# Routed-expert tile loop: the split of the down-projection weights into high and low parts moves one tile later on ScalarE and VectorE

A Trainium2 kernel in raw Bass, reviewed for correctness before it was run.

## The reference

~~~python
import numpy as np
import jax
import jax.numpy as jnp
def _softmax(x, axis=-1):
    return jax.nn.softmax(x, axis=axis)
def _gelu(x):
    return jax.nn.gelu(x, approximate=True)
def _silu(x):
    return jax.nn.silu(x)
def _sigmoid(x):
    return jax.nn.sigmoid(x)
def _layernorm(x, axis=-1, eps=1e-05):
    m = jnp.mean(x, axis=axis, keepdims=True)
    v = jnp.var(x, axis=axis, keepdims=True)
    return (x - m) / jnp.sqrt(v + eps)
def _scatter_add(tgt, idx, src, axis=0):
    return tgt.at[idx].add(src)
def _segment_sum(src, seg, n):
    return jax.ops.segment_sum(src, seg, n)
kernel_name = 'mk_hybrid_d1_jaxref_r8_27fb6d'
def setup_inputs(seed: int=0):
    np.random.seed(seed)
    _w = jnp.asarray
    def _L0_attn_a_setup():
        import jax, jax.numpy as jnp
        import numpy as np
        HID = 512
        NH = 128
        HD = 64
        DIN = NH * HD
        G = 8
        N = 128
        K = 4
        CS = 32
        EPS = 1e-05
        GROUP_SIZE = DIN // G
        CONV_DIM = DIN + 2 * G * N
        PROJ = DIN + CONV_DIM + NH
        def segment_sum(x):
            k = x.shape[-1]
            xe = jnp.broadcast_to(x[..., None], x.shape + (k,))
            xe = jnp.where(jnp.tril(jnp.ones((k, k), bool), -1), xe, 0.0)
            s = jnp.cumsum(xe, axis=-2)
            return jnp.where(jnp.tril(jnp.ones((k, k), bool), 0), s, -jnp.inf)
        key = jax.random.key(seed)
        ks = jax.random.split(key, 9)
        std = 0.02
        return {'hidden_states': jax.random.normal(ks[0], (2, 256, HID), jnp.float32), 'in_proj_w': jax.random.normal(ks[1], (PROJ, HID), jnp.float32) * std, 'conv_w': jax.random.normal(ks[2], (CONV_DIM, 1, K), jnp.float32) * 0.1, 'conv_b': jax.random.normal(ks[3], (CONV_DIM,), jnp.float32) * 0.01, 'dt_bias': jax.random.uniform(ks[4], (NH,), jnp.float32, -4.0, -2.0), 'A_log': jnp.log(jax.random.uniform(ks[5], (NH,), jnp.float32, 1.0, 16.0)), 'D': jnp.ones((NH,), jnp.float32), 'norm_w': jnp.ones((DIN,), jnp.float32), 'out_proj_w': jax.random.normal(ks[8], (HID, DIN), jnp.float32) * std}
    _L0_attn_a_in = _L0_attn_a_setup()
    def _L0_attn_b_setup():
        import jax, jax.numpy as jnp
        import numpy as np
        BLOCK_H = 32
        BLOCK_W = 32
        N_FEAT = 512
        K_FEAT = 512
        key = jax.random.key(seed)
        k1, k2, k3 = jax.random.split(key, 3)
        data = jax.random.normal(k1, (4, 128, K_FEAT), dtype=jnp.float32)
        weight = jax.random.normal(k2, (N_FEAT, K_FEAT), dtype=jnp.float32) * 0.02
        nb, kb = (N_FEAT // BLOCK_H, K_FEAT // BLOCK_W)
        block_pattern = jax.random.randint(k3, (nb, kb), 0, 2, dtype=jnp.int32)
        mask = jnp.repeat(jnp.repeat(block_pattern, BLOCK_H, axis=0), BLOCK_W, axis=1)
        return {'data': data, 'weight': weight, 'mask': mask}
    _L0_attn_b_in = _L0_attn_b_setup()
    def _L0_ffn_setup():
        import jax, jax.numpy as jnp
        import numpy as np
        HIDDEN = 512
        MOE_INTER = 128
        SHARED_INTER = 512
        NUM_EXPERTS = 16
        TOP_K = 2
        def _moe_forward(x, gate_w, w_gate_up, w_down, shared_w_gate_up, shared_w_down):
            orig_shape = x.shape
            x2 = x.reshape(-1, orig_shape[-1])
            gu_s = x2 @ shared_w_gate_up.T
            g_s, u_s = jnp.split(gu_s, 2, axis=-1)
            shared_out = jax.nn.silu(g_s) * u_s @ shared_w_down.T
            logits = x2 @ gate_w.T
            probs = jax.nn.softmax(logits, axis=-1)
            topk_vals, topk_idx = jax.lax.top_k(probs, TOP_K)
            topk_vals = topk_vals / jnp.sum(topk_vals, axis=-1, keepdims=True)
            combine = jnp.sum(jax.nn.one_hot(topk_idx, NUM_EXPERTS, dtype=x2.dtype) * topk_vals[..., None], axis=1)
            gu = jnp.einsum('th,eih->eti', x2, w_gate_up)
            g, u = jnp.split(gu, 2, axis=-1)
            act = jax.nn.silu(g) * u
            out_e = jnp.einsum('eti,ehi->eth', act, w_down)
            moe_out = jnp.einsum('eth,te->th', out_e, combine)
            return (moe_out + shared_out).reshape(orig_shape)
        key = jax.random.key(seed)
        ks = jax.random.split(key, 6)
        s = 0.02
        hidden_states = jax.random.normal(ks[0], (2, 256, HIDDEN), dtype=jnp.float32)
        gate_w = jax.random.normal(ks[1], (NUM_EXPERTS, HIDDEN), dtype=jnp.float32) * s
        w_gate_up = jax.random.normal(ks[2], (NUM_EXPERTS, 2 * MOE_INTER, HIDDEN), dtype=jnp.float32) * s
        w_down = jax.random.normal(ks[3], (NUM_EXPERTS, HIDDEN, MOE_INTER), dtype=jnp.float32) * s
        shared_w_gate_up = jax.random.normal(ks[4], (2 * SHARED_INTER, HIDDEN), dtype=jnp.float32) * s
        shared_w_down = jax.random.normal(ks[5], (HIDDEN, SHARED_INTER), dtype=jnp.float32) * s
        return {'hidden_states': hidden_states, 'gate_w': gate_w, 'w_gate_up': w_gate_up, 'w_down': w_down, 'shared_w_gate_up': shared_w_gate_up, 'shared_w_down': shared_w_down}
    _L0_ffn_in = _L0_ffn_setup()
    _d = {'L0_attn_a_hidden_states': _L0_attn_a_in['hidden_states'], 'L0_attn_a_in_proj_w': _L0_attn_a_in['in_proj_w'], 'L0_attn_a_conv_w': _L0_attn_a_in['conv_w'], 'L0_attn_a_conv_b': _L0_attn_a_in['conv_b'], 'L0_attn_a_dt_bias': _L0_attn_a_in['dt_bias'], 'L0_attn_a_A_log': _L0_attn_a_in['A_log'], 'L0_attn_a_D': _L0_attn_a_in['D'], 'L0_attn_a_norm_w': _L0_attn_a_in['norm_w'], 'L0_attn_a_out_proj_w': _L0_attn_a_in['out_proj_w'], 'L0_attn_b_weight': _L0_attn_b_in['weight'], 'L0_attn_b_mask': _L0_attn_b_in['mask'], 'L0_ffn_gate_w': _L0_ffn_in['gate_w'], 'L0_ffn_w_gate_up': _L0_ffn_in['w_gate_up'], 'L0_ffn_w_down': _L0_ffn_in['w_down'], 'L0_ffn_shared_w_gate_up': _L0_ffn_in['shared_w_gate_up'], 'L0_ffn_shared_w_down': _L0_ffn_in['shared_w_down']}
    _x0 = _d['L0_attn_a_hidden_states']
    _d['L0_attn_a_hidden_states'] = jax.random.normal(jax.random.fold_in(jax.random.key(seed), 1), (2, 512, 512), dtype=_x0.dtype)
    del _x0
    return _d
def reference(L0_attn_a_hidden_states, L0_attn_a_in_proj_w, L0_attn_a_conv_w, L0_attn_a_conv_b, L0_attn_a_dt_bias, L0_attn_a_A_log, L0_attn_a_D, L0_attn_a_norm_w, L0_attn_a_out_proj_w, L0_attn_b_weight, L0_attn_b_mask, L0_ffn_gate_w, L0_ffn_w_gate_up, L0_ffn_w_down, L0_ffn_shared_w_gate_up, L0_ffn_shared_w_down):
    def _L0_attn_a_ref(hidden_states, in_proj_w, conv_w, conv_b, dt_bias, A_log, D, norm_w, out_proj_w):
        import jax, jax.numpy as jnp
        import numpy as np
        HID = 512
        NH = 128
        HD = 64
        DIN = NH * HD
        G = 8
        N = 128
        K = 4
        CS = 32
        EPS = 1e-05
        GROUP_SIZE = DIN // G
        CONV_DIM = DIN + 2 * G * N
        PROJ = DIN + CONV_DIM + NH
        def segment_sum(x):
            k = x.shape[-1]
            xe = jnp.broadcast_to(x[..., None], x.shape + (k,))
            xe = jnp.where(jnp.tril(jnp.ones((k, k), bool), -1), xe, 0.0)
            s = jnp.cumsum(xe, axis=-2)
            return jnp.where(jnp.tril(jnp.ones((k, k), bool), 0), s, -jnp.inf)
        b, l, _ = hidden_states.shape
        zxbcdt = hidden_states @ in_proj_w.T
        gate = zxbcdt[..., :DIN]
        xBC = zxbcdt[..., DIN:DIN + CONV_DIM]
        dt = zxbcdt[..., DIN + CONV_DIM:]
        conv = jax.lax.conv_general_dilated(jnp.transpose(xBC, (0, 2, 1)), conv_w, (1,), [(K - 1, 0)], feature_group_count=CONV_DIM, dimension_numbers=('NCH', 'OIH', 'NCH'))
        xBC = jax.nn.silu(jnp.transpose(conv + conv_b[None, :, None], (0, 2, 1)))
        x = xBC[..., :DIN].reshape(b, l, NH, HD)
        B = xBC[..., DIN:DIN + G * N].reshape(b, l, G, N)
        C = xBC[..., DIN + G * N:].reshape(b, l, G, N)
        B = jnp.repeat(B, NH // G, axis=2)
        C = jnp.repeat(C, NH // G, axis=2)
        A = -jnp.exp(A_log)
        dt = jax.nn.softplus(dt + dt_bias)
        pad = (CS - l % CS) % CS
        def padl(t):
            return jnp.pad(t, [(0, 0), (0, pad)] + [(0, 0)] * (t.ndim - 2))
        D_res = D[None, None, :, None] * padl(x)
        xs = x * dt[..., None]
        Adt = A[None, None, :] * dt
        nc = (l + pad) // CS
        def chunk(t):
            return padl(t).reshape((b, nc, CS) + t.shape[2:])
        xs, B, C = (chunk(xs), chunk(B), chunk(C))
        Ac = jnp.transpose(chunk(Adt), (0, 3, 1, 2))
        A_cumsum = jnp.cumsum(Ac, axis=-1)
        L = jnp.exp(segment_sum(Ac))
        Gm = jnp.einsum('bcihn,bcjhn->bhcij', C, B)
        Y_diag = jnp.einsum('bhcij,bcjhd->bcihd', Gm * L, xs)
        decay_states = jnp.exp(A_cumsum[..., -1:] - A_cumsum)
        states = jnp.einsum('bckhn,bhck,bckhd->bchdn', B, decay_states, xs)
        A_tail = jnp.pad(A_cumsum[..., -1], ((0, 0), (0, 0), (1, 0)))
        decay_chunk = jnp.exp(segment_sum(A_tail))
        states = jnp.concatenate([jnp.zeros_like(states[:, :1]), states], axis=1)
        new_states = jnp.einsum('bhzc,bchdn->bzhdn', decay_chunk, states)
        states = new_states[:, :-1]
        state_decay = jnp.exp(A_cumsum)
        Y_off = jnp.einsum('bckhn,bchdn,bhck->bckhd', C, states, state_decay)
        y = (Y_diag + Y_off).reshape(b, l + pad, NH, HD) + D_res
        y = y[:, :l].reshape(b, l, DIN)
        y = y * jax.nn.silu(gate)
        yg = y.reshape(b, l, G, GROUP_SIZE)
        var = jnp.mean(yg * yg, axis=-1, keepdims=True)
        y = (yg * jax.lax.rsqrt(var + EPS)).reshape(b, l, DIN) * norm_w
        return y @ out_proj_w.T
    def _L0_attn_b_ref(data, weight, mask):
        import jax, jax.numpy as jnp
        import numpy as np
        BLOCK_H = 32
        BLOCK_W = 32
        N_FEAT = 512
        K_FEAT = 512
        N, K = weight.shape
        nb, kb = (N // BLOCK_H, K // BLOCK_W)
        block_mask = mask.reshape(nb, BLOCK_H, kb, BLOCK_W).astype(jnp.float32).sum(axis=(1, 3)) > 0
        elem_mask = jnp.repeat(jnp.repeat(block_mask, BLOCK_H, axis=0), BLOCK_W, axis=1)
        w_masked = weight * elem_mask.astype(weight.dtype)
        out = jnp.einsum('bsk,nk->bsn', data, w_masked)
        return out
    def _L0_ffn_ref(hidden_states, gate_w, w_gate_up, w_down, shared_w_gate_up, shared_w_down):
        import jax, jax.numpy as jnp
        import numpy as np
        HIDDEN = 512
        MOE_INTER = 128
        SHARED_INTER = 512
        NUM_EXPERTS = 16
        TOP_K = 2
        def _moe_forward(x, gate_w, w_gate_up, w_down, shared_w_gate_up, shared_w_down):
            orig_shape = x.shape
            x2 = x.reshape(-1, orig_shape[-1])
            gu_s = x2 @ shared_w_gate_up.T
            g_s, u_s = jnp.split(gu_s, 2, axis=-1)
            shared_out = jax.nn.silu(g_s) * u_s @ shared_w_down.T
            logits = x2 @ gate_w.T
            probs = jax.nn.softmax(logits, axis=-1)
            topk_vals, topk_idx = jax.lax.top_k(probs, TOP_K)
            topk_vals = topk_vals / jnp.sum(topk_vals, axis=-1, keepdims=True)
            combine = jnp.sum(jax.nn.one_hot(topk_idx, NUM_EXPERTS, dtype=x2.dtype) * topk_vals[..., None], axis=1)
            gu = jnp.einsum('th,eih->eti', x2, w_gate_up)
            g, u = jnp.split(gu, 2, axis=-1)
            act = jax.nn.silu(g) * u
            out_e = jnp.einsum('eti,ehi->eth', act, w_down)
            moe_out = jnp.einsum('eth,te->th', out_e, combine)
            return (moe_out + shared_out).reshape(orig_shape)
        return _moe_forward(hidden_states, gate_w, w_gate_up, w_down, shared_w_gate_up, shared_w_down)
    x = L0_attn_a_hidden_states
    x = x + _L0_attn_a_ref(_layernorm(x, axis=-1), L0_attn_a_in_proj_w, L0_attn_a_conv_w, L0_attn_a_conv_b, L0_attn_a_dt_bias, L0_attn_a_A_log, L0_attn_a_D, L0_attn_a_norm_w, L0_attn_a_out_proj_w)
    x = x + _L0_ffn_ref(_layernorm(x, axis=-1), L0_ffn_gate_w, L0_ffn_w_gate_up, L0_ffn_w_down, L0_ffn_shared_w_gate_up, L0_ffn_shared_w_down)
    x = x + _L0_attn_b_ref(_layernorm(x, axis=-1), L0_attn_b_weight, L0_attn_b_mask)
    x = x + _L0_ffn_ref(_layernorm(x, axis=-1), L0_ffn_gate_w, L0_ffn_w_gate_up, L0_ffn_w_down, L0_ffn_shared_w_gate_up, L0_ffn_shared_w_down)
    return x
_drawn_inputs = setup_inputs
def setup_inputs(seed=0):
    import zlib
    import numpy as np
    out = dict(_drawn_inputs(seed))
    spreads = {'L0_attn_a_D': (1.0, 0.2), 'L0_attn_a_norm_w': (1.0, 0.2)}
    factors = {'L0_attn_a_dt_bias': 8.0,
     'L0_attn_a_A_log': 8.0,
     'L0_ffn_gate_w': 3.69,
     'L0_ffn_w_gate_up': 3.447,
     'L0_ffn_w_down': 3.456}
    for name, (base, spread) in spreads.items():
        noise = np.random.default_rng([zlib.crc32(name.encode()), seed]).standard_normal(out[name].shape)
        drawn = base * np.exp(spread * noise) if base else spread * noise
        out[name] = jnp.asarray(drawn.astype(out[name].dtype))
    for name, factor in factors.items():
        out[name] = (out[name] * factor).astype(out[name].dtype)
    return out
~~~

## The kernel before

This version passed the check below.

Parts that the change does not touch are left out, as marked.

~~~python
import concourse.bass as bass
from concourse import mybir
from contextlib import ExitStack
TOK, HID = 1024, 512
BATCH = 2
SEQ = TOK // BATCH
HEADS, HD, STATE, GROUPS = 128, 64, 128, 8
DIN = HEADS * HD
GW = DIN // GROUPS
GH = HEADS // GROUPS
TAPS = 4
EPS = 1e-5
P = 128
TT = TOK // P
CH = SEQ // P
KT = HID // P
XT = GW // P
CONV = 2 + XT
EXPERTS, SHARED = 16, 4
BLOCKS = EXPERTS + SHARED
TILES = 2 * TOK // P + EXPERTS - 1
GU_RING, DN_RING, X_RING, Y_RING, H_RING = 4, 3, 4, 4, 3
LOG1P = (1.0, -0.49999905, 0.33330005, -0.24954559, 0.19678117, -0.15311863, 0.10614265, -0.057064202,
         0.019907162, -0.0032563785)
def hybrid_layer(nc, x_d, wconv_d, wgate_d, wout_d, wdt_d, cpar_d, gpar_d, dtb_d, alog_d,
# ... lines 26 to 28 left out
    ALU = mybir.AluOpType
    ACT = mybir.ActivationFunctionType
    AX = mybir.AxisListType.X
    ctx = ExitStack()
    with ctx:
        def sb(name, shape, dt=f32):
            return ctx.enter_context(nc.sbuf_tensor(name, shape, dt))
        def sem(name):
            return ctx.enter_context(nc.semaphore(name))
        X = sb("X", [P, TT, HID])
        xh = sb("xh", [P, KT, TOK], f32r)
        xl = sb("xl", [P, KT, TOK], f32r)
        NRAW = 4
# ... lines 42 to 48 left out
        BT, CT = quad[:, 0, :], quad[:, 1, :]
        Bt = quad[:, 2, :].rearrange("p (t n) -> p t n", t=TT)
        G = quad[:, 3, :].rearrange("p (t n) -> p t n", t=TT)
        Y = sb("Y", [P, TT, GW])
# ... lines 53 to 55 left out
        S = mem[:, 4352:5120].rearrange("p (u c n) -> p u c n", u=2, c=CH - 1)
        L = [mem[:, 2304 + SEQ * q:2304 + SEQ * q + SEQ] for q in range(4)] + [cv[:, 0, :], cv[:, 1, :]]
        acc = cv[:, 2:4, :]
        E = sb("E", [P, 3, (CH - 1) * P])
# ... lines 60 to 65 left out
        HPW = TT * 4 * GH
# ... lines 67 to 78 left out
        blocks32 = sb("blocks32", [P, P])
        tdn = [mem[:, 4096:4608], mem[:, 4608:5120], spare[:, HID:2 * HID]]
        hpf = hpt[:, :]
        xT = [v.rearrange("p (k n) -> p k n", k=KT) for v in (hpf[:, 0:HID], spare[:, 0:HID])]
# ... lines 83 to 127 left out
        bank = [ctx.enter_context(nc.psum_tensor(f"bank{n}", [P, HID], f32)) for n in range(8)]
        TR, DG, ST, OF = (3, 5), 4, 6, 7
# ... lines 130 to 158 left out
        c_rows = nc.dram_tensor("c_rows", (GROUPS, GH, TOK), f32, kind="Internal").ap()
        e_rows = nc.dram_tensor("e_rows", (GROUPS, GH, TOK), f32, kind="Internal").ap()
        xn_dram = nc.dram_tensor("xn_dram", (TOK, HID), f32, kind="Internal").ap()
        slots_y = nc.dram_tensor("slots_y", (TILES * P, HID), f32, kind="Internal").ap()
# ... lines 163 to 175 left out
        NCONV, NGATE = CONV * BATCH, 2 * TT
        NBIG = NCONV + NGATE + TT
        UNITS = XT * BATCH
        PIECES = CONV + 2 * KT + XT
# ... lines 180 to 200 left out
        LATE = 10
# ... lines 202 to 226 left out
        LR, ER = 8, 3
# ... lines 228 to 255 left out
        tw_in = [sem(f"tw_in{q}") for q in range(GU_RING)]
        td_in = [sem(f"td_in{q}") for q in range(DN_RING)]
        tx_in = [sem(f"tx_in{q}") for q in range(X_RING)]
        ty_out = [sem(f"ty_out{q}") for q in range(Y_RING)]
# ... lines 260 to 262 left out
        tx_mm, tx_ok = sem("tx_mm"), sem("tx_ok")
        td_hi, td_lo, th_hi, th_lo = sem("td_hi"), sem("td_lo"), sem("th_hi"), sem("th_lo")
        tg_mm, tg_th, tg_hg, tg_h = sem("tg_mm"), sem("tg_th"), sem("tg_hg"), sem("tg_h")
        ty_mm, ty_ok, cmb = sem("ty_mm"), sem("ty_ok"), sem("cmb")
        YB = (5, 6)
        DN_BANKS = ((4, 6, 7), (4, 5, 6, 7))
# ... lines 269 to 277 left out
        W_SLOT = [0, 1, 2, 3, 4, 5, 6, 7, 8, 9, 2, 3, 4, 5, 0, 1, 8, 9, 6, 7, 10, 2, 3, 4, 5, 8]
        W_LAST = ([2 * p + 2 for p in range(CONV)] + [NCONV + TT] * KT + [NCONV + 2 * TT] * KT + [NBIG] * XT)
        W_TICK = [0, 0] + [2 * p - 3 for p in range(2, CONV)] + [16, 16, 17, 18, 20, 21, 22, 23] \
# ... lines 281 to 291 left out
        R_SLOT = [p % NRAW for p in range(PIECES)]
        R_COUNT = [R_SLOT.count(n) for n in range(NRAW)]
# ... lines 294 to 301 left out
        EARLY = [ST, OF, DG, 1, 2, 0, OF, DG]
        LATER = [(k - 2) % 3 for k in range(NBIG)]
        BANKS = EARLY + LATER[len(EARLY):]
# ... lines 305 to 323 left out
        TR_ORDER = ["B0", "B1", "G0", "G1"] + [f"x{u}" for u in range(UNITS)]
# ... lines 325 to 343 left out
        T_B, T_G, T_X, A_, B_, C_, D_ = 4, 6, 8, 9, 10, 11, 11
        def unit(u):
            return u // 2, u % 2
        NORM_AT = NCONV + NGATE + 2
# ... lines 348 to 357 left out
        GATES = [(t, b) for t in range(XT // 2) for b in range(BATCH)] \
# ... lines 359 to 369 left out
        PREP = dict(dt=24, scan=27, tokc=29, diff=31, tables=31, decay=12, cend=14)
        TOKENS_AT = 1
        FFN_ORDER = [("gu", 0, 0), ("gu", 1, 0), ("gu", 0, 1), ("gu", 1, 1), ("dn", None, 0), ("dn", None, 1)]
        def hidden_rows(i, j, low):
# ... lines 374 to 376 left out
            return (wl if low else wh)[:, s, :].rearrange("p (a b) -> p a b", a=4)
        def down_rows(tau, low):
            return (al if low else ah)[:, tau % 2, :, :].rearrange("p a b -> p (a b)")
        def hid_rows(tau, low):
            return (wl if low else wh)[:, 10, tau % 2 * P:(tau % 2 + 1) * P]
        def job(run, tau):
            return run * TILES + tau
        def uses(ring, run, tau):
            return run * len(range(tau % ring, TILES, ring)) + tau // ring + 1
        block = ctx.enter_context(nc.Block())
        @block.sync
        def _(sp):
# ... lines 389 to 466 left out
            def tile_gate_up(run, tau):
                if tau >= GU_RING:
                    sp.wait_ge(tg_mm, job(run, tau - GU_RING) + 1)
                elif run:
                    sp.wait_ge(tg_mm, TILES)
                e = sp.value_load(own[0:1, tau:tau + 1], min_val=0, max_val=EXPERTS - 1)
                sp.dma_start(tgu[tau % GU_RING], experts[bass.ds(e, 1), :, 0:2, :].rearrange("e p k n -> p (e k) n")
                             ).then_inc(tw_in[tau % GU_RING], 16)
            def tile_down(run, tau):
                if tau >= DN_RING:
                    sp.wait_ge(td_lo, job(run, tau - DN_RING) + 1)
                elif run:
                    sp.wait_ge(td_lo, TILES)
                e = sp.value_load(own[0:1, tau:tau + 1], min_val=0, max_val=EXPERTS - 1)
                sp.dma_start(tdn[tau % DN_RING], experts[bass.ds(e, 1), :, 2, :].rearrange("e p n -> p (e n)")
                             ).then_inc(td_in[tau % DN_RING], 16)
            def tile_out(run, tau):
                sp.wait_ge(ty_ok, job(run, tau) + 1)
                sp.dma_start(slots_y[tau * P:(tau + 1) * P, :], ybuf[tau % Y_RING]).then_inc(
                    ty_out[tau % Y_RING], 16)
            xnv = xn_dram.rearrange("(t p) h -> p t h", p=P)
            for run in range(2):
# ... lines 489 to 501 left out
                for tau in range(GU_RING):
                    tile_gate_up(run, tau)
                    if tau < DN_RING:
                        tile_down(run, tau)
                for p in range(NRAW):
                    shared_in(second, p)
                for k in range(TILES + 2):
                    if k + GU_RING < TILES:
                        tile_gate_up(run, k + GU_RING)
                    if DN_RING <= k - 1 + DN_RING < TILES:
                        tile_down(run, k - 1 + DN_RING)
                    if k >= 2:
                        tile_out(run, k - 2)
# ... lines 515 to 527 left out
        def _(pool):
# ... lines 529 to 563 left out
            pool.wait_ge(rt_ok, 1)
            pool.tensor_tensor(rl[:, :, :], rraw[:, :, :], rh[:, :, :], ALU.subtract).then_inc(rt_ok, 1)
            def tick(i, k):
                u = k - (D_ + 1)
# ... lines 568 to 599 left out
                for p in range(PIECES - XT):
                    if W_TICK[p] == k:
                        now(pool, w_hi, i, p + 1)
                        inc(pool.tensor_tensor(wl[:, W_SLOT[p], :], raw[:, R_SLOT[p], :],
                                               wh[:, W_SLOT[p], :], ALU.subtract), w_lo)
                if k - T_G in (1, 2):
                    b = k - T_G - 1
# ... lines 607 to 625 left out
            def w_part(i, p):
                now(pool, f_hi, i, p + 1)
                inc(pool.tensor_tensor(wl[:, p, :], raw[:, p % NRAW, :], wh[:, p, :], ALU.subtract), f_lo)
            def t_gather(run, tau):
                if tau >= X_RING:
                    pool.wait_ge(tx_mm, job(run, tau - X_RING) + 1)
                elif run:
                    pool.wait_ge(tx_mm, TILES)
                pool.indirect_dma_start(cv[:, tau % X_RING, :], None, xn_dram,
                                        bass.IndirectOffsetOnAxis(ap=toks[:, tau:tau + 1], axis=0),
# ... lines 636 to 640 left out
            for run in range(2):
# ... lines 642 to 646 left out
                pool.wait_ge(xn_out, 32 * (run + 1))
                for tau in range(TILES):
                    t_gather(run, tau)
                    if tau in (6, 8, 10, 12):
# ... lines 651 to 657 left out
                    if run == 0 and tau in (18, 19, 20, 21):
                        kt = tau - 18
                        pool.wait_ge(sp_hi, kt + 1)
                        pool.tensor_tensor(wl[:, 6 + kt, :], wsp[:, kt, :], wh[:, 6 + kt, :],
                                           ALU.subtract).then_inc(sp_lo, 1)
                    if tau in (26, 28):
                        w_part(second, NRAW + tau // 2 - 13)
                for q in range(Y_RING):
                    pool.wait_ge(ty_out[q], 16 * uses(Y_RING, run, max(n for n in range(TILES) if n % Y_RING == q)))
                for t in range(TT):
                    for c in range(2):
                        pool.indirect_dma_start(
                            back(c, t), None, slots_y,
                            bass.IndirectOffsetOnAxis(ap=slot[:, c * TT + t:c * TT + t + 1], axis=0),
                            bounds_check=TILES * P - 1).then_inc(ga_in[t], 16)
        @block.scalar
        def _(act):
# ... lines 675 to 685 left out
            def rows_norm(n, t):
# ... lines 687 to 689 left out
                if n == 2 and t == 1:
                    act.wait_ge(tx_mm, TILES)
                dst = xn_row(t) if n % 2 else cv[:, t % 4, :]
                nc.scalar.activation(dst, X[:, t, :], ACT.Identity, scale=rs8[:, t:t + 1],
# ... lines 694 to 920 left out
            def hidden_hi(i, j):
                now(act, f_h, i, j + 1)
                if i % 2:
                    act.wait_ge(ty_mm, job(i // 2, TILES))
                before(act, dn_mm, i, TT)
                inc(nc.scalar.activation(hidden_rows(i, j, 0), gt[:, j % 2, :].rearrange("p (a b) -> p a b", a=4),
                                         ACT.Copy), a_hi)
            def t_rows_evac(run, tau):
                act.wait_ge(tx_mm, job(run, tau) + 1)
                if tau >= 2:
                    act.wait_ge(tg_mm, job(run, tau - 2) + 1)
                nc.scalar.activation(xT[tau % 2], b4(tau % 2), ACT.Copy).then_inc(tx_ok, 1)
            def t_tanh(run, tau):
                act.wait_ge(tg_mm, job(run, tau) + 1)
                if tau >= H_RING:
                    act.wait_ge(th_lo, job(run, tau - H_RING) + 1)
                nc.scalar.activation(thid[tau % H_RING], bank[2 + tau % 2][:, 0:P], ACT.Tanh,
                                     scale=0.5).then_inc(tg_th, 1)
            def t_down_hi(run, tau):
                act.wait_ge(td_in[tau % DN_RING], 16 * uses(DN_RING, run, tau))
                if tau < 2:
                    now(act, dn_mm, 2 * run, TT)
                else:
                    act.wait_ge(ty_mm, job(run, tau - 2) + 1)
                nc.scalar.activation(down_rows(tau, 0), tdn[tau % DN_RING], ACT.Copy).then_inc(td_hi, 1)
            def t_hid_hi(run, tau):
                act.wait_ge(tg_h, job(run, tau) + 1)
                nc.scalar.activation(hid_rows(tau, 0), thid[tau % H_RING], ACT.Copy).then_inc(th_hi, 1)
            def t_out(run, tau):
                act.wait_ge(ty_mm, job(run, tau) + 1)
                if tau >= Y_RING:
                    act.wait_ge(ty_out[tau % Y_RING], 16 * uses(Y_RING, run, tau - Y_RING))
                nc.scalar.activation(ybuf[tau % Y_RING], bank[YB[tau % 2]][:, :], ACT.Copy).then_inc(ty_ok, 1)
            for run in range(2):
                if run == 1:
                    between_norms()
                first, second = 2 * run, 2 * run + 1
                hidden_tanh(first, 0)
                act.wait_ge(rt_dve, run * 3 + 2)
                nc.scalar.activation(pr[:, :, :], pr[:, :, :], ACT.Exp).then_inc(rt_dve, 1)
                hidden_tanh(first, 1)
                hidden_hi(first, 0)
                act.wait_ge(row_ok, run + 1)
                act.wait_ge(lane_ok, 2)
                for u in range(2 * TT):
                    nc.scalar.activation(one_r[:, u, :], iota128, ACT.Abs, scale=-1.0,
                                         bias=row_f[:, u:u + 1]).then_inc(row_far, 1)
                hidden_hi(first, 1)
                hidden_tanh(first, 2)
                hidden_tanh(first, 3)
                hidden_hi(first, 2)
                hidden_hi(first, 3)
                for k in range(-2, TILES + 2):
                    if 0 <= k < TILES:
                        t_tanh(run, k)
                        t_down_hi(run, k)
                        t_hid_hi(run, k)
                    if k + 2 < TILES:
                        t_rows_evac(run, k + 2)
                    if 0 <= k - 2:
                        t_out(run, k - 2)
                    if 1 <= k <= 4:
                        w_part(second, k - 1)
                    if run == 0 and 11 <= k <= 14:
                        if k == 11:
                            act.wait_ge(sp_ok, 1)
                        nc.scalar.activation(wh[:, k - 5, :], wsp[:, k - 11, :], ACT.Copy).then_inc(sp_hi, 1)
                    if 20 <= k <= 21:
                        w_part(second, k - 16)
                for j in range(4):
                    hidden_tanh(second, j)
                    hidden_hi(second, j)
        @block.vector
        def _(dve):
            credit(dve, (wo_lo, lg1_ok, ss_add, taps, conv_ok, xs_ok, s_step, s_ok, off_ok, ydiag_ok, gate_ok, dcol_ok,
                         nrm_ok, y_lo, res_ok, f_hg, f_h, a_lo, dn_acc))
            steps = [0]
            def step(instr):
                steps[0] += 1
                instr.then_inc(dve_self, 1)
                dve.wait_ge(dve_self, steps[0])
                return steps[0]
            TS, STT, TTn = nc.vector.tensor_scalar, nc.vector.scalar_tensor_tensor, nc.vector.tensor_tensor
            def norm_parts(n):
                def stats(t):
                    if n == 0 and t % 2 == 0:
                        dve.wait_ge(x_in[t // 2], 16)
                    elif n == 2:
                        now(dve, dn_acc, 1, t + 1)
                        dve.wait_ge(cmb, 2 * (t + 1))
                    elif n == 3:
                        dve.wait_ge(pe_step, 6 + t)
                        TTn(X[:, t, :], X[:, t, :], bank[t][:, :], ALU.add).then_inc(sp_acc, 1)
                        dve.wait_ge(sp_acc, t + 1)
                    nc.vector.bn_stats(bst[:, t, :], X[:, t, :]).then_inc(ln_st, 1)
# ... lines 1016 to 1025 left out
                def xn(t):
# ... lines 1027 to 1030 left out
                    if n == 2 and t == 0:
                        dve.wait_ge(tx_mm, TILES)
                    dst = xn_row(t) if n % 2 else cv[:, t % 4, :]
                    TS(dst, X[:, t, :], mv[:, t, 0:1], rs8[:, t:t + 1], ALU.subtract,
                       ALU.mult).then_inc(ln_xn, 1)
                def lo(t):
                    dve.wait_ge(ln_hi, n * TT + t + 1)
                    TTn(xl[:, :, t * P:(t + 1) * P], ln_bank(n, t), xh[:, :, t * P:(t + 1) * P],
                        ALU.subtract).then_inc(ln_lo, 1)
                return stats, means, inverse, xn, lo
            def first_norm():
# ... lines 1042 to 1053 left out
                dve.wait_ge(act_step, 1)
                step(TTn(wl[:, 10, :], dtraw, wh[:, 10, :], ALU.subtract))
                lo(0)
                inverse(1)
# ... lines 1058 to 1066 left out
            def tick(i, k):
                def out_weight_lo(p):
                    kt = p - (PIECES - XT)
                    now(dve, w_hi, i, p + 1)
                    inc(STT(wl[:, W_SLOT[p], :], raw[:, R_SLOT[p], :], gpar[:, kt:kt + 1],
                            wh[:, W_SLOT[p], :], ALU.mult, ALU.subtract), wo_lo)
                for p in range(PIECES - XT, PIECES - 1):
                    if W_TICK[p] == k:
                        out_weight_lo(p)
                u = k - (B_ - 1)
                if 0 <= u < UNITS:
# ... lines 1078 to 1083 left out
                    else:
                        before(dve, diag_mm, i, UNITS)
                    inc(TTn(xs[:, u % 3, :, :].rearrange("p c (h d) -> p c h d", d=HD),
                            b4(tr_bank(f"x{u}")).rearrange("p c (h d) -> p c h d", d=HD),
                            hp[:, b * CH:(b + 1) * CH, 1, 2 * pair:2 * pair + 2].unsqueeze(3)
# ... lines 1089 to 1144 left out
                if LATE <= u < UNITS:
# ... lines 1146 to 1148 left out
                    if u == LATE:
                        now(dve, g_ok, i, 2)
                    inc(TTn(L[n % LR], L[n % LR], G[:, b * CH:(b + 1) * CH, :].rearrange("p c i -> p (c i)"),
                            ALU.mult), lg1_ok)
                n = k - 3 - NCONV
                if BATCH <= n < NGATE:
                    b = GATES[n][1]
                    now(dve, sq_ok, i, n + 1)
                    if n > BATCH:
                        now(dve, ss_add, i, n - BATCH)
                    inc(TTn(acc[:, b, :], acc[:, b, :], sq(n), ALU.add), ss_add)
                if NCONV <= k < NCONV + NGATE:
                    n = k - NCONV
# ... lines 1162 to 1167 left out
                for t, m in y_evac(k):
                    now(dve, y_hi, i, 2 * t + m + 1)
                    inc(TTn(al[:, m, :, :], rows_of(t, m), ah[:, m, :, :], ALU.subtract), y_lo)
                    if closing(i) and (t, m) == (TT - 2, 0):
                        inverse1(0)
# ... lines 1173 to 1216 left out
            def table_of_rests():
                dve.wait_ge(pe_step, 5)
                for m in range(2):
                    step(TTn(table(2, m), heads_bank((OF, DG)[m]), table(0, m), ALU.subtract))
                assert steps[0] == PREP["diff"], steps
            for k in range(NBIG + 4):
# ... lines 1223 to 1239 left out
            for run in range(2):
# ... lines 1241 to 1271 left out
                def places():
# ... lines 1273 to 1278 left out
                    step(nc.vector.tensor_tensor_scan(ends[:, :], ones16[:, :], nblk[:, :], 0.0, ALU.mult, ALU.add))
                    step(TTn(begin[:, :], ends[:, :], nblk[:, :], ALU.subtract))
                    step(TS(begin[:, :], begin[:, :], float(P), -1.0, ALU.mult, ALU.add))
                    step(TTn(place, rank[:, 0:TT, :], begin[:, :].unsqueeze(1).to_broadcast(wide), ALU.add))
                    for n in range(2):
                        last = TTn(hot[:, n, :, :], hot[:, n, :, :], place, ALU.mult)
                    step(last)
                    step(nc.vector.tensor_reduce(slot_f[:, :], hot.rearrange("p n t e -> p (n t) e"), axis=AX,
                                                 op=ALU.add))
                    nc.vector.tensor_copy(slot[:, :], slot_f[:, :]).then_inc(slots_ok, 1)
                def owners():
                    late = [1, 32, EXPERTS]
                    step(TTn(past, ends[0:1, :].unsqueeze(1).to_broadcast(late),
                             iota_f[0:1, :].unsqueeze(2).to_broadcast(late), ALU.is_le))
                    step(nc.vector.tensor_reduce(own_f[:, :], past, axis=AX, op=ALU.add))
# ... lines 1294 to 1299 left out
                def tiles_of_slots():
                    span = [P, 2 * TT, 32]
                    step(TTn(base_f, slot_f[:, :], row_f[:, :], ALU.subtract))
                    step(TTn(one_t, base_f.unsqueeze(2).to_broadcast(span),
                             step_f[:, :].unsqueeze(1).to_broadcast(span), ALU.is_equal))
                def parts_of_tokens():
# ... lines 1306 to 1308 left out
                    for n in range(2):
                        us = slice(n * TT, (n + 1) * TT)
                        TTn(parts[:, 1, us, :], one_t[:, us, :],
                            step_f[:, 0:TT].unsqueeze(2).to_broadcast([P, TT, 32]), ALU.mult)
                def rows_of_slots():
# ... lines 1314 to 1322 left out
                    now(dve, dn_acc, first, t + 1)
                    n = 2 * TT * run + 2 * t
                    for c in range(2):
                        if c:
                            dve.wait_ge(cmb, n + 1)
                        STT(X[:, t, :], back(c, t), topw[:, t, c:c + 1], X[:, t, :], ALU.mult,
                            ALU.add).then_inc(cmb, 1)
                def hidden_gate(i, j):
                    now(dve, f_th, i, j + 1)
                    inc(STT(gt[:, j % 2, :], gt[:, j % 2, :], 1.0, bank[j % 2][:, :], ALU.add,
                            ALU.mult), f_hg)
                def hidden_up(i, j):
                    now(dve, f_hg, i, j + 1)
                    now(dve, u_mm, i, j + 1)
                    inc(TTn(gt[:, j % 2, :], gt[:, j % 2, :], bank[2 + j % 2][:, :], ALU.mult), f_h)
                def hidden_lo(i, j):
                    now(dve, a_hi, i, j + 1)
                    inc(TTn(hidden_rows(i, j, 1), gt[:, j % 2, :].rearrange("p (a b) -> p a b", a=4),
                            hidden_rows(i, j, 0), ALU.subtract), a_lo)
                def hidden(i, j):
                    hidden_gate(i, j)
                    hidden_up(i, j)
                    hidden_lo(i, j)
                def add_down(i, t):
                    now(dve, dn_mm, i, t + 1)
                    ring = DN_BANKS[i % 2]
                    inc(STT(X[:, t, :], bank[ring[t % len(ring)]][:, :], 0.5, X[:, t, :],
                            ALU.mult, ALU.add), dn_acc)
                def t_hidden(tau):
                    n = job(run, tau) + 1
                    dve.wait_ge(tg_th, n)
                    hid = thid[tau % H_RING]
                    STT(hid, hid, 1.0, bank[2 + tau % 2][:, 0:P], ALU.add, ALU.mult).then_inc(tg_hg, 1)
                    dve.wait_ge(tg_hg, n)
                    TTn(hid, hid, bank[2 + tau % 2][:, P:2 * P], ALU.mult).then_inc(tg_h, 1)
                    dve.wait_ge(td_hi, n)
                    TTn(down_rows(tau, 1), tdn[tau % DN_RING], down_rows(tau, 0), ALU.subtract).then_inc(td_lo, 1)
                    dve.wait_ge(th_hi, n)
                    TTn(hid_rows(tau, 1), hid, hid_rows(tau, 0), ALU.subtract).then_inc(th_lo, 1)
                first, second = 2 * run, 2 * run + 1
                for b in range(BATCH):
                    dve.wait_ge(rt_mm, run * BATCH + b + 1)
                    nc.vector.tensor_copy(cv[0:EXPERTS, b, :], bank[1 + 2 * b][0:EXPERTS, :]).then_inc(rt_out, 1)
                hidden_gate(first, 0)
                hidden_up(first, 0)
                dve.wait_ge(rt_tr, run + 1)
                lg = bank[5][:, 0:TT * EXPERTS].rearrange("p (t e) -> p t e", e=EXPERTS)
                nc.vector.tensor_reduce(r8[:, :], lg, axis=AX, op=ALU.max).then_inc(rt_dve, 1)
                dve.wait_ge(rt_dve, run * 3 + 1)
                TTn(pr[:, :, :], lg, r8[:, :].unsqueeze(2).to_broadcast([P, TT, EXPERTS]),
                    ALU.subtract).then_inc(rt_dve, 1)
                dve.wait_ge(rt_dve, run * 3 + 3)
                step(nc.vector.tensor_reduce(r8[:, :], pr[:, :, :], axis=AX, op=ALU.add))
                step(nc.vector.reciprocal(r8[:, :], r8[:, :]))
                step(TTn(pr[:, :, :], pr[:, :, :], r8[:, :].unsqueeze(2).to_broadcast([P, TT, EXPERTS]),
                         ALU.mult))
                for t in range(TT):
                    last = nc.vector.max(top[:, t, :], pr[:, t, :])
                step(last)
                for t in range(TT):
                    last = nc.vector.max_index(topi[:, t, :], top[:, t, :], pr[:, t, :])
                step(last)
                step(nc.vector.tensor_copy(topf[:, :, :], topi[:, :, 0:2]))
                for n in range(2):
                    last = TTn(hot[:, n, :, :], iota_f[:, 0:EXPERTS].unsqueeze(1).to_broadcast(wide),
                               topf[:, :, n].unsqueeze(2).to_broadcast(wide), ALU.is_equal)
                step(last)
                TTn(pick[:, 0:TT, :], hot[:, 0, :, :], hot[:, 1, :, :], ALU.add).then_inc(rt_pick, 1)
                step(TTn(r8[:, :], top[:, :, 0], top[:, :, 1], ALU.add))
                step(TS(r8[:, :], r8[:, :], 2.0, None, ALU.mult))
                step(nc.vector.reciprocal(r8[:, :], r8[:, :]))
                step(TTn(topw[:, :, :], top[:, :, 0:2], r8[:, :].unsqueeze(2).to_broadcast([P, TT, 2]),
                         ALU.mult))
                places()
                slots_rows()
                hidden_gate(first, 1)
                hidden_up(first, 1)
                owners()
                hidden_lo(first, 0)
                tiles_of_slots()
                parts_of_tokens()
                hidden_lo(first, 1)
                rows_of_slots()
                hidden_gate(first, 2)
                hidden_up(first, 2)
                for t in range(TOKENS_AT):
                    add_down(first, t)
                toks_out()
                hidden_gate(first, 3)
                hidden_up(first, 3)
                hidden_lo(first, 2)
                hidden_lo(first, 3)
                for t in range(TOKENS_AT, TT):
                    add_down(first, t)
                for tau in range(TILES):
                    t_hidden(tau)
                    if run == 0 and 1 <= tau <= KT:
                        if tau == 1:
                            dve.wait_ge(spm_in, 16)
                        nc.vector.tensor_reduce(msum[:, tau - 1, :], mski[:, tau - 1, :]
                                                .rearrange("p (n b) -> p n b", b=32), axis=AX,
                                                op=ALU.add).then_inc(mask_sum, 1)
                    if run == 0 and tau == 7:
                        dve.wait_ge(mask_mm, 1)
                        TS(mon[:, :, :].rearrange("p k n -> p (k n)"), bank[4][:, 0:KT * HID // 32], 0.0,
                           None, ALU.is_gt).then_inc(mask_on, 1)
                def combined_down(t):
                    dve.wait_ge(cmb, 2 * TT * run + 2 * (t + 1))
                    add_down(second, t)
                hidden(second, 0)
                combine(0)
                hidden(second, 1)
                combine(1)
                hidden_gate(second, 2)
                combine(2)
                hidden_up(second, 2)
                combine(3)
                hidden_lo(second, 2)
                combine(4)
                hidden_gate(second, 3)
                hidden_up(second, 3)
                if run == 0:
                    stats2, means2, inverse2, xn2, lo2 = norm_parts(2)
                combined_down(0)
                hidden_lo(second, 3)
                for t in range(1, CH):
                    combined_down(t)
                    if run == 0:
                        stats2(t - 1)
                    if t == 1:
                        combine(5)
                if run == 0:
# ... lines 1455 to 1474 left out
        def _(pe):
# ... lines 1476 to 1646 left out
            for run in range(2):
# ... lines 1648 to 1677 left out
                def gate_up(i, a, b, n, within=None):
# ... lines 1679 to 1684 left out
                    elif i % 2:
                        pe.wait_ge(tx_ok, job(run, TILES))
                        pe.wait_ge(tg_h, job(run, TILES))
                    elif j:
                        pe.wait_ge(rt_out, run * BATCH + n + 1)
# ... lines 1690 to 1698 left out
                def down(i, b):
# ... lines 1700 to 1702 left out
                    for t in range(CH * b, CH * b + CH):
# ... lines 1704 to 1707 left out
                        elif i % 2:
                            now(pe, dn_acc, i - 1, TT)
                            pe.wait_ge(ty_ok, job(run, TILES))
                        for a in range(2):
                            j = 2 * b + a
# ... lines 1713 to 1733 left out
                                  pick[:, t:t + 1, :].to_broadcast([P, TT - t, EXPERTS]),
                                  start=False, stop=t == TT - 1)
                    last.then_inc(rt_rank, 1)
                def tokens():
                    pe.wait_ge(tok_hot, run + 1)
                    for u in range(2 * TT):
                        for a in range(2):
                            last = mm(bank[5][:, 3 * P:3 * P + 32], one_r[:, u, :], parts[:, a, u, :],
                                      start=u == 0 and a == 0, stop=u == 2 * TT - 1 and a == 1)
                    last.then_inc(tok_mm, 1)
                def t_rows(tau):
                    pe.wait_ge(tx_in[tau % X_RING], 16 * uses(X_RING, run, tau))
                    if tau >= 2:
                        pe.wait_ge(tx_ok, job(run, tau - 2) + 1)
                    else:
                        now(pe, f_h, 2 * run, 4)
                    for kt in range(KT):
                        last = nc.tensor.transpose(b4(tau % 2)[:, kt, :], cv[:, tau % X_RING, kt * P:(kt + 1) * P],
                                                   ident[:, :])
                    last.then_inc(tx_mm, 1)
                def t_gate_up(tau):
                    pe.wait_ge(tx_ok, job(run, tau) + 1)
                    pe.wait_ge(tw_in[tau % GU_RING], 16 * uses(GU_RING, run, tau))
                    if tau >= 2:
                        pe.wait_ge(tg_h, job(run, tau - 2) + 1)
                    else:
                        now(pe, f_h, 2 * run, 4)
                    for a in range(2):
                        for kt in range(KT):
                            last = mm(bank[2 + tau % 2][:, a * P:(a + 1) * P],
                                      tgu[tau % GU_RING][:, a, kt * P:(kt + 1) * P], xT[tau % 2][:, kt, :],
                                      start=kt == 0, stop=kt == KT - 1)
                    last.then_inc(tg_mm, 1)
                def t_down(tau):
                    pe.wait_ge(th_lo, job(run, tau) + 1)
                    if tau >= 2:
                        pe.wait_ge(ty_ok, job(run, tau - 2) + 1)
                    else:
                        now(pe, dn_acc, 2 * run, TT)
                    three(bank[YB[tau % 2]][:, :], hid_rows(tau, 0), hid_rows(tau, 1), down_rows(tau, 0),
                          down_rows(tau, 1), True, True, True).then_inc(ty_mm, 1)
                first, second = 2 * run, 2 * run + 1
                router(0)
                gate_up(first, 0, 0, 0)
                for t in range(CH, TT):
                    transpose_rows(2 * run + 1, t)
                if run == 0:
                    now(pe, res_ok, GROUPS - 1, TT)
                gate_up(first, 0, 0, 1)
                router(1)
                gate_up(first, 1, 0, 0, logits_rows)
                gate_up(first, 1, 0, 1)
                gate_up(first, 0, 1, 0, ranks)
                gate_up(first, 0, 1, 1)
                gate_up(first, 1, 1, 0)
                gate_up(first, 1, 1, 1)
                down(first, 0)
                down(first, 1)
                for tau in range(2):
                    t_rows(tau)
                for k in range(TILES + 2):
                    if k < TILES:
                        t_gate_up(k)
                    if k + 2 < TILES:
                        t_rows(k + 2)
                    if k >= 2:
                        t_down(k - 2)
                    if run == 0 and k == 7:
                        pe.wait_ge(mask_sum, KT)
                        mm(bank[4][:, 0:KT * HID // 32], blocks32[:, :], msum[:, :, :].rearrange("p k n -> p (k n)"),
                           start=True, stop=True).then_inc(mask_mm, 1)
# ... lines 1805 to 1810 left out
def kernel(**inputs):
# ... lines 1812 to 1852 left out
    aps = [nc.dram_tensor(k + "_d", v.shape, mybir.dt.from_np(v.dtype), kind="ExternalInput").ap()
           for k, v in arrays.items()]
    out = nc.dram_tensor("out", (TOK, HID), mybir.dt.float32, kind="ExternalOutput").ap()
    heads = nc.dram_tensor("heads_scratch", (GROUPS, P, TT * 5 * GH), mybir.dt.float32, kind="Internal").ap()
    rows = nc.dram_tensor("rows_scratch", (GROUPS, 3 * GH, TOK), mybir.dt.bfloat16, kind="Internal").ap()
# ... lines 1858 to 1861 left out
~~~

## The change

The split of each tile's down weights into high and low parts comes off the path from gate-up to the hidden activations. ScalarE now runs `t_hid_hi` right after `t_tanh` and makes the high part of the previous tile's down weights later in the trip. VectorE makes the low part in a new `t_down_lo`, one tile behind `t_hidden`. TensorE gains an explicit wait on `td_lo` before each down matmul, since `th_lo` no longer implies it.

~~~diff
--- before.py
+++ after.py
@@ -972,12 +972,13 @@
                 hidden_hi(first, 3)
                 for k in range(-2, TILES + 2):
                     if 0 <= k < TILES:
                         t_tanh(run, k)
-                        t_down_hi(run, k)
                         t_hid_hi(run, k)
                     if k + 2 < TILES:
                         t_rows_evac(run, k + 2)
+                    if 0 <= k - 1 < TILES:
+                        t_down_hi(run, k - 1)
                     if 0 <= k - 2:
                         t_out(run, k - 2)
                     if 1 <= k <= 4:
                         w_part(second, k - 1)
@@ -1354,12 +1355,13 @@
                     hid = thid[tau % H_RING]
                     STT(hid, hid, 1.0, bank[2 + tau % 2][:, 0:P], ALU.add, ALU.mult).then_inc(tg_hg, 1)
                     dve.wait_ge(tg_hg, n)
                     TTn(hid, hid, bank[2 + tau % 2][:, P:2 * P], ALU.mult).then_inc(tg_h, 1)
-                    dve.wait_ge(td_hi, n)
-                    TTn(down_rows(tau, 1), tdn[tau % DN_RING], down_rows(tau, 0), ALU.subtract).then_inc(td_lo, 1)
                     dve.wait_ge(th_hi, n)
                     TTn(hid_rows(tau, 1), hid, hid_rows(tau, 0), ALU.subtract).then_inc(th_lo, 1)
+                def t_down_lo(tau):
+                    dve.wait_ge(td_hi, job(run, tau) + 1)
+                    TTn(down_rows(tau, 1), tdn[tau % DN_RING], down_rows(tau, 0), ALU.subtract).then_inc(td_lo, 1)
                 first, second = 2 * run, 2 * run + 1
                 for b in range(BATCH):
                     dve.wait_ge(rt_mm, run * BATCH + b + 1)
                     nc.vector.tensor_copy(cv[0:EXPERTS, b, :], bank[1 + 2 * b][0:EXPERTS, :]).then_inc(rt_out, 1)
@@ -1415,8 +1417,12 @@
                 for t in range(TOKENS_AT, TT):
                     add_down(first, t)
                 for tau in range(TILES):
                     t_hidden(tau)
+                    if tau:
+                        t_down_lo(tau - 1)
+                    if tau == TILES - 1:
+                        t_down_lo(tau)
                     if run == 0 and 1 <= tau <= KT:
                         if tau == 1:
                             dve.wait_ge(spm_in, 16)
                         nc.vector.tensor_reduce(msum[:, tau - 1, :], mski[:, tau - 1, :]
@@ -1765,8 +1771,9 @@
                                       start=kt == 0, stop=kt == KT - 1)
                     last.then_inc(tg_mm, 1)
                 def t_down(tau):
                     pe.wait_ge(th_lo, job(run, tau) + 1)
+                    pe.wait_ge(td_lo, job(run, tau) + 1)
                     if tau >= 2:
                         pe.wait_ge(ty_ok, job(run, tau - 2) + 1)
                     else:
                         now(pe, dn_acc, 2 * run, TT)
~~~

## The check

The check is the build for the chip, then a run in the instruction-level simulator with its race detector on. The run must end, and the outputs must be finite and agree with the reference within bounds. The ways it can end:

A. it passes
B. a data race: two accesses to the same memory (SBUF, PSUM or DRAM) that nothing orders, a PSUM bank conflict among them
C. a semaphore race: a wait that different increments can meet, or an increment or clear that is not ordered with a wait and can change what the wait sees
D. deadlock or hang: instructions wait on each other for ever, whether the build finds the cycle, the simulator stops, or the run times out
E. NaN or inf turns up in an output or on the way
F. wrong values: finite, but they differ from the reference by more than the check allows
G. a read of memory that was never written or still holds another tile's data, or an access out of bounds
H. the build refuses the kernel: no space, an operand or instruction that the hardware rules do not allow, or a check of the builder such as low-precision accumulation
I. the chip stops the program with an error

## The review, before the run

`TILES` is 2*1024/128 + 15 = 31.

**Counts.** ScalarE calls `t_down_hi(run, k - 1)` for k = 1..31 inside `range(-2, TILES + 2)`, which gives 31 calls in order. VectorE calls `t_down_lo(tau - 1)` for tau = 1..30 and then `t_down_lo(30)`, also 31. The waits of `job(run, tau) + 1` match in both runs. Only VectorE increments `td_lo`. Safe.

**Deadlock.** ScalarE trip k waits in `t_down_hi(k-1)` for `ty_mm` of tile k-3. That is `t_down(k-3)` in TensorE trip k-1.
- It needs `td_lo(k-3)` from VectorE trip k-2, which needs `td_hi(k-3)` from ScalarE trip k-2.
- `t_out(k-2)` needs `t_down(k-2)`, whose `td_hi` comes from ScalarE trip k-1.
- SP's `tile_down(k+2)` waits for `td_lo(k-1)` and is first needed at ScalarE trip k+3.
- The mask matmul at k = 7 itself waits only for `mask_sum` from tau 1..4, and `t_down(5)` ahead of it needs `td_lo(5)` from VectorE trip 6, before VectorE waits for `mask_mm` at tau 7.

No cycle found.

**Down weights.** `ah[:, tau % 2]` is guarded by `act.wait_ge(ty_mm, job(run, tau - 2) + 1)` in `t_down_hi`. `al` follows through `td_hi`. The new `pe.wait_ge(td_lo, ...)` orders the matmul's read after the write. `tdn` reuse is guarded by `td_lo` on SP. Safe.

**`thid` ring of 3.** `t_tanh` waits for `th_lo` of tau-3, the last reader. Safe.

**Banks and output.** The banks of `t_gate_up` are released by `tg_h`, those of `t_down` by `ty_ok`, and `ybuf` by `ty_out`. None of this changes.

**Hidden rows, the place that deserves the least trust.** `hid_rows` is `[:, 10, tau % 2 * P:(tau % 2 + 1) * P]` of `wh` and `wl`, two blocks of 128 columns. Tile tau overwrites what `t_down(tau-2)` reads.

`t_hid_hi` waits only for `act.wait_ge(tg_h, job(run, tau) + 1)`. It has no wait of its own on `ty_mm`. Before the change, `t_down_hi(run, k)` stood directly in front of it, and its wait on `ty_mm` of tau-2 also protected this slot. That wait now comes later and one tile behind.

With tau = 2, TensorE trip 2 runs `t_gate_up(2)`, `t_rows(4)`, then `t_down(0)`, which reads `hid_rows(0)`. ScalarE trip 2 runs `t_tanh(2)` after `tg_mm` reaches 3, which `t_gate_up(2)` signals before `t_down(0)`. VectorE then raises `tg_h` to 3, and `t_hid_hi(2)` writes `wh[:, 10, 0:P]`.

The other possible sources of order do not help:
- `t_down_hi(0)` in ScalarE trip 1 takes the `tau < 2` branch and waits on `dn_mm`.
- `t_rows_evac(3)` waits on `t_rows(3)` in TensorE trip 1.
- VectorE never waits on `ty_mm` in this loop.
- `t_out(0)` waits for `ty_mm` 1, but it comes after `t_hid_hi(2)` in trip 2.

In steady state, before `t_hid_hi(k)` ScalarE has waited only for `t_down(k-3)`, through `t_out` in trip k-1. The slot needs `t_down(k-2)`, so the order is one tile short for k = 2..30 in both runs.

The overlap is also plausible in time. `t_rows(4)` can hold TensorE on a gather while ScalarE and VectorE finish their short operations.

The low half has the same gap. `TTn(hid_rows(tau, 1), ...)` follows only `th_hi(tau)`, so VectorE's write to `wl[:, 10, ...]` is not ordered after `t_down(tau-2)` either.

**First tiles.** `t_hid_hi(0)` no longer follows the `dn_mm` wait. However, `tg_mm` for tile 0 comes after both `down(first, ...)` calls in TensorE program order. The Trainium skill's TensorE page says that matmuls complete in that order. Safe.

**Numerics and shapes.** The operands and arithmetic are unchanged. If the overwrite landed early, tile tau's hidden values would be multiplied with tile tau-2's weights, but the race detector should report the unordered pair first.

Chances: A 2%, B 92%, C 1%, D 1%, E 0.5%, F 2.5%, G 0.5%, H 0.5%, I 0%.

Forecast: B

## The result

The version failed with a data race.

~~~text
RaceCondition: Single-core race (core 0)
WRITE(wh) without proper synchronization with prior op READ(wh) which is PE instruction #7863, but this WRITE is only synchronized with PE instructions through #7857.
Prior Instruction I-15407 :  PE Matmult out=[dt.float32@bank5_set:[[512, 128], [1, 512]]] in=[dt.float32r@al_set:[[1024, 128], [1, 512]], dt.float32r@wh_set+5120:[[5632, 128], [1, 128]]] start_tensor_calc=False stop_tensor_calc=False tile_size=(128, 128) tile_position=(0, 0) 
Current Instruction I-6741 : ACT Activation wait:S[tg_h]>=3 out=[dt.float32r@wh_set+5120:[[5632, 128], [1, 128]]] in=[dt.float32@E_set+256:[[1152, 128], [1, 128]], 0, 1, 0] func=ActivationFunctionType.Copy  update:S[th_hi]++1
~~~

## The repair

A later version passed the same check. Against the failing version:

~~~diff
--- before.py
+++ after.py
@@ -372,19 +372,19 @@
         FFN_ORDER = [("gu", 0, 0), ("gu", 1, 0), ("gu", 0, 1), ("gu", 1, 1), ("dn", None, 0), ("dn", None, 1)]
         def hidden_rows(i, j, low):
             if j < 2:
                 return (al if low else ah)[:, j, :, :]
             s = (10, 0)[j - 2] if i % 2 else 7 + j
             return (wl if low else wh)[:, s, :].rearrange("p (a b) -> p a b", a=4)
         def down_rows(tau, low):
             return (al if low else ah)[:, tau % 2, :, :].rearrange("p a b -> p (a b)")
         def hid_rows(tau, low):
-            return (wl if low else wh)[:, 10, tau % 2 * P:(tau % 2 + 1) * P]
+            return (wl if low else wh)[:, 10, tau % 4 * P:(tau % 4 + 1) * P]
         def job(run, tau):
             return run * TILES + tau
         def uses(ring, run, tau):
             return run * len(range(tau % ring, TILES, ring)) + tau // ring + 1
         block = ctx.enter_context(nc.Block())
         @block.sync
         def _(sp):
             xv = x_d.rearrange("(t p) h -> p t h", p=P)
             for n in range(4):
@@ -939,18 +939,20 @@
             def t_down_hi(run, tau):
                 act.wait_ge(td_in[tau % DN_RING], 16 * uses(DN_RING, run, tau))
                 if tau < 2:
                     now(act, dn_mm, 2 * run, TT)
                 else:
                     act.wait_ge(ty_mm, job(run, tau - 2) + 1)
                 nc.scalar.activation(down_rows(tau, 0), tdn[tau % DN_RING], ACT.Copy).then_inc(td_hi, 1)
             def t_hid_hi(run, tau):
                 act.wait_ge(tg_h, job(run, tau) + 1)
+                if tau >= 4:
+                    act.wait_ge(ty_mm, job(run, tau - 4) + 1)
                 nc.scalar.activation(hid_rows(tau, 0), thid[tau % H_RING], ACT.Copy).then_inc(th_hi, 1)
             def t_out(run, tau):
                 act.wait_ge(ty_mm, job(run, tau) + 1)
                 if tau >= Y_RING:
                     act.wait_ge(ty_out[tau % Y_RING], 16 * uses(Y_RING, run, tau - Y_RING))
                 nc.scalar.activation(ybuf[tau % Y_RING], bank[YB[tau % 2]][:, :], ACT.Copy).then_inc(ty_ok, 1)
             for run in range(2):
                 if run == 1:
                     between_norms()
~~~

## Which parts matter

Each of these was run through the same check:

- only the part of the repair at lines 381 to 381 (from `return (wl if low else wh)[:, 10, tau % 2 * P:(tau % 2 + 1) * P]`) of the failing version: passed the check
- only the part of the repair at lines 948 to 948 (from `nc.scalar.activation(hid_rows(tau, 0), thid[tau % H_RING], ACT.Copy).t`) of the failing version: failed with a data race, as before

## Why

`hid_rows` gives each tile one of two 128-column blocks in the 512-column slot 10 of `wh` and `wl`, chosen by `tau % 2`. Tile tau therefore overwrites what the matmuls of `t_down(tau - 2)` read.

`t_hid_hi` itself waits only for `act.wait_ge(tg_h, job(run, tau) + 1)`, which says nothing about `t_down(tau - 2)`. Before the change, `t_down_hi(run, k)` ran just ahead of `t_hid_hi(run, k)` on ScalarE. Its `act.wait_ge(ty_mm, job(run, tau - 2) + 1)` covered the hidden rows as well as `ah`. The change moved that call behind `t_hid_hi` and one tile back, so the borrowed guard was lost.

The message fits this:
- The writer waits for `S[tg_h]>=3`. Since `job(run, tau) + 1 = 3` holds only for run 0, tau 2, it is `t_hid_hi(0, 2)`. Its source `E_set+256` agrees with `thid[2]` if the ring lies in `E` at 128 columns each.
- The destination `wh_set+5120` is 10 × 512, the first 128 columns of slot 10, where `hid_rows` puts an even tile.
- The reader writes `bank5`, which is `YB[0]`, with its 128-column operand from the same address, so the tile is even. In run 0 before tile 2, that is `t_down(0)`.

TensorE trip 2 runs `t_gate_up(2)`, `t_rows(4)`, `t_down(0)`. `tg_h` reaches 3 through `t_gate_up(2)` and VectorE, so the write is ordered only after that gate-up. If #7857 is its last matmul, four transposes are #7858 to #7861 and `three` starts at #7862. #7863 would then be its second matmul. The body of `three` is left out above, so this count is consistent but not proved.

The latest `ty_mm` wait ahead of `t_hid_hi(k)` is that of `t_out(k - 3)`, in trip k-1. One tile is missing. VectorE's write of the low part follows `th_hi(tau)` with no wait on `ty_mm` of its own, so it has the same gap by the code. The message names only `wh`.

The line of the repair that removes the fault is `return (wl if low else wh)[:, 10, tau % 4 * P:(tau % 4 + 1) * P]`. Alone it passed. Reuse now comes after four tiles, and the needed order already exists:
- `t_out(k - 3)` in trip k-1 waits for `t_down(k - 3)`, which TensorE runs after `t_down(k - 4)`.
- `t_down_hi(k - 2)` in the same trip waits for `ty_mm` of tile k-4 itself.
- VectorE inherits this order through `th_hi`.

Four quarters of 128 fill the 512 columns of slot 10, and the calls visible in this loop use other slots. This is a cure, since the bytes are now separate until an ordered reuse.

The added `if tau >= 4:` wait on `ty_mm` of `tau - 4` is redundant with the four quarters. Alone, with two blocks, it failed with a data race as before. It skips tiles 2 and 3, and for later tiles it asks for a tile two earlier than the one whose rows are overwritten.

A wait in `t_hid_hi` on `ty_mm` of `tau - 2` for `tau >= 2`, with the two blocks kept, should also give the order. It would tie `t_hid_hi` to `t_down(tau - 2)` again (not run). No run shows whether the overlap ever corrupted values.

## On a chip

The fault could do harm on a chip: the Trainium skill's architecture overview says that engines run in parallel and synchronize only through semaphores, and the code has none between these two accesses. ScalarE could replace the hidden rows before `t_down(tau - 2)` has used them, giving wrong sums. Whether the timing would allow it is not shown.

## The review in hindsight

The review named the fault and chose the right letter. The deciding step was to ask what the moved call had guarded besides its own buffer: "its wait on `ty_mm` of tau-2 also protected this slot."

It then worked tile 2 through with the TensorE order `t_gate_up(2)`, `t_rows(4)`, `t_down(0)`. It closed the other sources of order one by one: the `dn_mm` branch of `t_down_hi(0)`, `t_rows_evac(3)`, and `t_out(0)` coming too late in the trip. The tool reported that very write, `t_hid_hi(2)` of run 0 with `tg_h` at 3.

Its steady-state statement that the order is "one tile short" also explains the runs of the parts. Spreading the rows over four quarters supplies more than the missing tile, while a wait on tau-4 with two blocks does not. Its claim about the low half in `wl` follows from the code, though the message does not confirm it.

## What to carry to other kernels

When a call with a wait moves later in an engine's program, list every buffer written after its old place whose reuse depended on that wait, including buffers the call itself never touches. For each, compare the ring depth with the newest reader that the remaining waits cover. A deeper ring can close the gap, as the four quarters did here; a wait aimed at a tile older than the one being overwritten does not.
